# A change to a kernel

A Trainium2 kernel in raw Bass. Each change is traced through the code before it is run; then its result is given, and at the end why.

## The inputs

From the reference program:

~~~python
kernel_name = 'mk_gnn_resnorm_d4_gnn_r16_df1ee5'
~~~

The reference program's inputs, by name, type and shape:

~~~text
x: float32 [6250, 128]
src: int32 [106250]
dst: int32 [106250]
edge_attr_128: float32 [106250, 128]
edge_attr_3: float32 [106250, 3]
L0_gnn_W: float32 [128, 128]
L0_gnn_attn_l: float32 [128]
L0_gnn_attn_r: float32 [128]
L1_gnn_global_feat: float32 [1, 128]
L1_gnn_W_c: float32 [384, 128]
L1_gnn_b_c: float32 [128]
L1_gnn_W1: float32 [128, 128]
L1_gnn_b1: float32 [128]
L1_gnn_W2: float32 [128, 128]
L1_gnn_b2: float32 [128]
L1_gnn_W3: float32 [128, 128]
L1_gnn_b3: float32 [128]
L2_gnn_W1: float32 [128, 128]
L2_gnn_as1: float32 [128]
L2_gnn_ad1: float32 [128]
L2_gnn_We1: float32 [3, 128]
L2_gnn_ae1: float32 [128]
L2_gnn_b1: float32 [128]
L2_gnn_g1: float32 [128]
L2_gnn_be1: float32 [128]
L2_gnn_W2: float32 [128, 128]
L2_gnn_as2: float32 [128]
L2_gnn_ad2: float32 [128]
L2_gnn_We2: float32 [3, 128]
L2_gnn_ae2: float32 [128]
L2_gnn_b2: float32 [128]
L2_gnn_g2: float32 [128]
L2_gnn_be2: float32 [128]
L2_gnn_W3: float32 [128, 128]
L2_gnn_as3: float32 [128]
L2_gnn_ad3: float32 [128]
L2_gnn_We3: float32 [3, 128]
L2_gnn_ae3: float32 [128]
L2_gnn_b3: float32 [128]
L2_gnn_g3: float32 [128]
L2_gnn_be3: float32 [128]
L3_gnn_W1: float32 [5, 128, 128]
L3_gnn_b1: float32 [5, 128]
L3_gnn_W2: float32 [5, 128, 128]
L3_gnn_b2: float32 [5, 128]
L3_gnn_bn1_g: float32 [5, 128]
L3_gnn_bn1_b: float32 [5, 128]
L3_gnn_bn2_g: float32 [5, 128]
L3_gnn_bn2_b: float32 [5, 128]
L3_gnn_bn3_g: float32 [5, 128]
L3_gnn_bn3_b: float32 [5, 128]
~~~

## The kernel

This version passes the check below. Parts that the changes do not touch are left out, as marked.

~~~python
from contextlib import ExitStack
import concourse.bass as bass
from concourse import mybir
F32 = mybir.dt.float32
BF16 = mybir.dt.bfloat16
F16 = mybir.dt.float16
F32R = mybir.dt.float32r
I32 = mybir.dt.int32
ALU = mybir.AluOpType
ACT = mybir.ActivationFunctionType
AX = mybir.AxisListType
P = 128
N = 6250
E = 106250
D = 128
NB = -(-N // P)
GB = 5
NBP = -(-NB // (2 * GB)) * 2 * GB
NP = NBP * P
W = 4
TE = W * P
T = -(-E // TE)
TP = T + 1
U = 16
NG = 8
RT = 16
TG = 1
NTG = RT // TG
TITER = T // RT
assert T % RT == 0
K = -(-(T + NB - 1) // U) * U
KJ = -(-K // P)
KP = KJ * P
KW = KP * W
KS = KP + 2 * U
KT = K + U + 8
AHEAD = 3
# ... lines 38 to 43 stand in the diff
RUN = 16
NV = -(-(W * T) // RUN)
NH = 3
PAIR = 2
C = D + 4
DEN, FS, MAX, ER = 0, 1, D + 1, D + 2
R = D + 1
RC = D + 2
CH = 400
NCH = NP // CH
MASKED = 1.0e30
EMPTY = 5.0e29
EPS = 1e-5
GIN = 5
L1U = 8
ET = W * T
DUMP = NB * P
BINS = NB + 1
HT = ET // 2
ABOVE = 2.0 ** 18
PIECE = 11
assert BINS <= 64 and ET * P < ABOVE
RG = 4
LATE = 12
NT = 5
WD = 504
NWIN = -(-(NB * P) // WD)
NKEY = NB * NWIN
AT = -(-E // P)
SU = 16
STREAMS = 2
PASSES = 3
AK = STREAMS * PASSES * K
assert AK >= AT + NKEY - 1
AJ = -(-AK // P)
assert AJ * P == AK
PER = STREAMS * K
DROP = NB * P * NWIN
assert NV * RUN == ET and NV % 2 == 0
DW = 6
DC = 4 * WD
GS = 4
GROUPS = -(-NB // GS)
XE = 3
X0 = 2 * GROUPS - 2
assert X0 + -(-NB // XE) + 2 < NB
PAD_DST = NBP * P
L2VECS = ("b", "g", "be")
GVECS = ("b1", "b2", "bn1_g", "bn1_b", "bn2_g", "bn2_b", "bn3_g", "bn3_b")
def build(nc, a, out):
    ctx = ExitStack()
    with ctx:
        pe, dve, act, pool, sp = nc.tensor, nc.vector, nc.scalar, nc.gpsimd, nc.sync
        def sb(name, cols, dt=F32, parts=P):
            return ctx.enter_context(nc.sbuf_tensor(name, [parts, cols], dt))
        def dram(name, shape, dt=F32):
            return nc.dram_tensor(name, shape, dt).ap()
        src_pad = dram("src_pad", (TP, TE), I32)
# ... lines 102 to 107 stand in the diff
        sums_t = dram("sums_t", (P, NP))
        by_src = dram("by_src", (ET * P, RC))
        counts = dram("counts", ((NB + 1) * P * NWIN, WD), F16)
        adj = counts.rearrange("(i p w) c -> i p (w c)", p=P, w=NWIN)
        of_steps = dram("of_steps", (2, P, AK))
        step_rows = dram("step_rows", (2, AK), I32)
        joint = dram("joint", (1, 1))
        joint_at = dram("joint_at", (1, 1), I32)
        sorted_ids = dram("sorted_ids", (ET, 2 * P))
        X = sb("x_nodes", NBP * D)
        XTa = sb("xT_a", NP)
        XTb = sb("xT_b", NP)
        ident = sb("ident", P)
        ident_b = sb("ident_b", P, BF16)
        ones = sb("ones", P)
        iota_p = sb("iota_p", 1)
        iota_row = sb("iota_row", P)
        Wst = sb("w_static", 8 * D)
        vec = sb("vectors", 128)
        aff = sb("affine", 2)
        base_col = sb("bin_start", 1)
        stat = sb("stats", 6 * 4 * (NBP // (2 * GB)))
        small = sb("small", 64)
        aloop = sb("aloop", 3)
        rows5 = [sb(f"rows5_{h}", GB * D) for h in range(2)]
        Wcur = sb("w_cur", D + 2)
        cur = sb("cur", 4)
        step_col = sb("step_col", KJ)
        run_dst = sb("run_dst", 1)
        er0 = sb("er_0", NBP)
        step_idx = sb("step_idx", KJ, I32)
        gat_only = ctx.enter_context(ExitStack())
        def gsb(name, cols, dt=F32, parts=P):
            return gat_only.enter_context(nc.sbuf_tensor(name, [parts, cols], dt))
        S = gsb("state", NBP * C)
        dve_tab = gsb("dve_table", 3 * KT, I32, 1)
        act_tab = gsb("act_table", 2 * KT, I32, 1)
        pe_tab = gsb("pe_table", KT, I32, 1)
        freetab = gsb("free_table", T // TG, I32, 1)
        fresh = gsb("new_block", KP)
        src_cols = gsb("src_cols", ET)
        dst_cols = gsb("dst_cols", ET)
        Wext = gsb("w_ext", 4 * (D + 2))
        src_idx = gsb("src_idx", ET, I32)
        extra = gsb("extra_counts", NV * NBP, F16)
        staging = gsb("gat_stage", 2 * GB * RC)
# ... lines 154 to 165 stand in the diff
        um = [XTa[:, (8 + i) * MC:(9 + i) * MC] for i in range(4)]
        pt = [XTb[:, i * MC:(i + 1) * MC] for i in range(8)]
        pw = [XTb[:, 8 * MC + i * TE:8 * MC + (i + 1) * TE] for i in range(4)]
        PS = ctx.enter_context(nc.psum_tensor("ps", [P, 8 * 512], F32))
        src_steps, dst_steps = src_cols[:, 0:PER + STREAMS], dst_cols[:, 0:PER + STREAMS]
        window_ids = src_cols[:, PER:PER + WD // 2].bitcast(mybir.dt.int16)
        evicted = [al_cols[:, i * WD // 2:(i + 1) * WD // 2].bitcast(F16) for i in range(2 * STREAMS)]
        node1 = [Wst[:, i * P:(i + 1) * P].bitcast(BF16) for i in range(4)]
        carry = Wst[:, 4 * P:5 * P].bitcast(F16)
        node2 = [staging[:, i * WD // 2:(i + 1) * WD // 2].bitcast(BF16) for i in range(2 * STREAMS)]
        keep_tab, at_tab = (rows5[i][0:1, :].bitcast(I32) for i in range(2))
        assert 2 * STREAMS * WD // 2 <= KW and PER + 2 * U <= GB * D and PER + WD // 2 <= ET
        pos = S[:, 0:ET].bitcast(I32)
        node_ids = XTb[:, NP - 3328:NP].bitcast(mybir.dt.int16)
        def bank(i, cols=512):
            return PS[:, i * 512:i * 512 + cols]
        sems = {}
        for name in ("chain", "load", "load2", "store", "stage", "mm", "evac", "out",
                     "s_ready", "bcast", "old_max", "masked", "weights", "transposed",
                     "pw_ready", "product", "summed", "leaky", "act_a", "act_b", "m_ready",
                     *[f"rows{g}" for g in range(NTG)], *[f"got{g}" for g in range(NTG)], "tiles",
                     *[f"dl{g}" for g in range(NG)], "fetched", "stats", "added", "eq", "eq2", "ranked", "open", "memset", "room",
                     *[f"ld{h}" for h in range(NT)], *[f"st{h}" for h in range(RG)],
                     *[f"kept{h}" for h in range(NH)]):
            sems[name] = ctx.enter_context(nc.semaphore(name))
        sem_list = list(sems.values())
        q = sems
        sem_range = range(min(s.num for s in sem_list), max(s.num for s in sem_list) + 1)
        assert len(sem_range) == len(sem_list)
        def end_phase(pool_dmas=()):
            for name, count in pool_dmas:
                pool.wait_ge(q[name], count)
            if pool_dmas:
                pool.dma_reset(sem_range)
            nc.all_engine_barrier(sems_to_clear=sem_range)
        def settled(eng):
            eng.sem_inc(q["open"], 1)
        class Serial:
            def __init__(self):
# ... lines 205 to 235 left out
        s(pool, lambda: pool.affine_select(out=ident[:, :], in_=ident[:, :], compare_op=ALU.not_equal,
                                           fill=1.0, base=0, pattern=[[-1, P]], channel_multiplier=1))
        s(pool, lambda: pool.iota(iota_p[:, :], pattern=[[0, 1]], base=0, channel_multiplier=1,
# ... lines 239 to 248 left out
        pad_i = XTb[0:1, 0:TE * TP - E].bitcast(I32)
        dump_i = XTb[0:1, 2048:2048 + TE * TP - E].bitcast(I32)
# ... lines 251 to 265 left out
        n_pad = 3 * (TE * TP - E)
        load(row(flat(ea3_pad)[3 * E:]), XTa[0:1, 0:n_pad])
        tail0 = (ET // L1U - 1) * L1U * P
        load(tail_rows[0:E - tail0, :], a["edge_attr_128"][tail0:E, :])
        left = L1U * P - (E - tail0)
# ... lines 271 to 304 left out
        with nc.allow_non_contiguous_dma(reason="vectors laid along partitions"):
            for i, (dst, src) in enumerate(loads):
                (sp, act)[i % 2].dma_start(dst, src).then_inc(q["load"], 16)
            run_i = XTb[0:NV, 2047:2048].bitcast(I32)
            sp.dma_start(run_i, col(a["dst"][0:E:RUN * P])).then_inc(q["load"], 16)
            firsts = XTb[0:1, 1024:1024 + T].bitcast(I32)
            sp.dma_start(firsts, row(a["dst"][0:1 + (T - 1) * TE:TE])).then_inc(q["load"], 16)
# ... lines 312 to 331 left out
        BC, SLOT, NEED = range(3)
# ... lines 333 to 335 left out
        change = XTb[0:1, 3072:3072 + KP]
# ... lines 337 to 343 left out
        s(dve, lambda: dve.tensor_copy(run_dst[0:NV, :], run_i))
# ... lines 345 to 361 left out
        def by_tile(j, to, pad):
            n = min(P, T - j * P)
            return sp, lambda: sp.dma_start(to[0:n, j * TE:(j + 1) * TE], pad[j * P:j * P + n, :]), 16
        s.together(*[by_step(j, *x) for j in range(KJ) for x in ((dstR, dst_pad, TE), (eaR, ea3_pad, 3 * TE))],
# ... lines 366 to 369 left out
        s.together(*[(dve, lambda j=j, v=dlocR[:, j * TE:(j + 1) * TE]: dve.tensor_scalar(
            v, v, b128[:, j:j + 1], None, ALU.subtract)) for j in range(KJ)])
        s(dve, lambda: dve.tensor_copy(dlocB, dlocR))
        s.together((sp, lambda: sp.dma_start(dloc_rows[0:KP, :].rearrange("(j p) e -> p j e", p=P),
                                             dlocB.rearrange("p (j e) -> p j e", e=TE)), 16),
                   (sp, lambda: sp.dma_start(dloc_rows[KP:KP + NG, :], dlocB[0:NG, 0:TE]), 16))
# ... lines 376 to 382 left out
        s(dve, lambda: dve.tensor_copy(src_cols[:, :], alR[:, 0:ET]))
        s(dve, lambda: dve.tensor_copy(src_idx[:, :], alR[:, 0:ET]))
        s(dve, lambda: dve.tensor_copy(dlocR, dstT))
        to_cols(dlocR, alR)
        s(dve, lambda: dve.tensor_copy(dst_cols[:, :], alR[:, 0:ET]))
        again = XTa[:, 0:ET - RUN]
        s(dve, lambda: dve.tensor_tensor(again, alR[:, RUN:ET], alR[:, 0:ET - RUN], ALU.is_equal))
        s(dve, lambda: dve.scalar_tensor_tensor(dst_cols[:, RUN:], again, 0.25, dst_cols[:, RUN:], ALU.mult, ALU.add))
# ... lines 391 to 398 left out
        steptab = XTb[0:1, 0:3 * KP].bitcast(I32)
        s.together(*[(sp, lambda r=r, o=r * KP: sp.dma_start(
            steptab[:, o:o + KP].rearrange("a (j p) -> a j p", p=P),
            rows5[0][r * KJ:(r + 1) * KJ, 0:P].bitcast(I32)), 16) for r in range(3)])
        rowtab = lambda r, o, n=K: steptab[:, r * KP + o:r * KP + o + n]
# ... lines 404 to 414 left out
        s(dve, lambda: dve.tensor_scalar(change, change, MASKED / C, None, ALU.mult))
        s(pe, lambda: pe.matmul(PS[:, 0:KP], ones[0:1, :], change, start=True, stop=True))
        s(dve, lambda: dve.tensor_copy(fresh[:, :], PS[:, 0:KP]))
# ... lines 418 to 421 left out
        for l in range(3):
            w0 = VB[f"We{l}0"]
            s(pe, lambda: pe.matmul(PS[:, 3 * l:3 * l + 3], vcol(f"ae{l}").to_broadcast([P, P]),
# ... lines 425 to 445 left out
        def positions():
            size = HT
            hits = [XTa[:, i * size:(i + 1) * size] for i in range(15)] + \
                [XTb[:, i * size:(i + 1) * size] for i in range(15)] + \
                [ring[:, i * size:(i + 1) * size] for i in range(20)]
            hit = [v.bitcast(BF16) for v in hits]
            assert len(hit) >= BINS
# ... lines 453 to 457 left out
            count, cum = S[:, ET:2 * ET], S[:, 5 * KW:5 * KW + ET]
            whole = count.bitcast(I32)
            pieces = S[:, 5 * KW + ET:5 * KW + ET + HT].bitcast(F16)
            best = S[:, 0:ET]
# ... lines 462 to 482 left out
            def matrices():
                s.together((dve, lambda: dve.tensor_scalar(lower, iota_row[:, :], iota_p[:, :], None, ALU.is_gt)),
                           (dve, lambda: dve.tensor_scalar(below[:, 0:64], iota_row[:, 0:64], iota_p[:, :], None, ALU.is_gt)),
                           (dve, lambda: dve.tensor_scalar(below[:, 64:P], iota_row[:, 0:64], iota_p[:, :], None, ALU.is_gt)),
# ... lines 487 to 490 left out
            def bin_starts():
# ... lines 492 to 494 left out
                s(pe, lambda: pe.matmul(PS[:, 1024:1025], below[0:64, :], cum[0:64, ET - 1:ET], start=True, stop=True))
# ... lines 496 to 503 left out
            def rank_bins():
                s.wait(pe)
                for b in range(BINS):
                    if b >= 4:
                        pe.wait_ge(q["summed"], b - 3)
                    for h in range(2):
                        to = PS[:, b % 4 * 1024 + h * 512:b % 4 * 1024 + h * 512 + HT]
                        pe.matmul(to, earlier, hit[b][:, h * HT:(h + 1) * HT], start=True, stop=False)
                        m = pe.matmul(to, choose[:, b:b + 1].to_broadcast([P, P]), pieces[:, h * HT:(h + 1) * HT],
# ... lines 513 to 535 left out
                s(dve, lambda: dve.tensor_copy(dst.rearrange("p (j k w) -> p j w k", j=KJ, w=W),
                                               PS[:, 2048:2048 + KW].rearrange("p (j w k) -> p j w k", j=KJ, w=W)))
            for l in range(3):
                for c in range(3):
                    v = eaR.rearrange("p (n c) -> p n c", c=3)[:, :, c]
                    w = vl[:, 3 * l + c:3 * l + c + 1]
                    if c == 0:
                        s(dve, lambda: dve.tensor_scalar(alR, v, w, None, ALU.mult))
                    else:
                        s(dve, lambda: dve.scalar_tensor_tensor(alR, v, w, alR, ALU.mult, ALU.add))
                to_cols(alR, al_cols[:, (l + 1) * KW:(l + 2) * KW])
            s(dve, lambda: dve.memset(al_cols[:, 0:KW], 0.0))
        def extra_counts(s):
            at, block = XTa[:, 3072:3072 + ET], XTa[:, 3072 + ET:3072 + 2 * ET]
            whole = XTa[:, 3072 + 2 * ET:3072 + 3 * ET].bitcast(I32)
            room = 3072 + 2 * ET
            size = P + NBP
            one = [XTa[:, room + i * size // 2:room + (i + 1) * size // 2].bitcast(BF16) for i in range(8)]
            off = [XTa[:, room + 4 * size + i * size:room + 4 * size + (i + 1) * size] for i in range(2)]
            whole = XTa[:, 3072 + 2 * ET:3072 + 3 * ET].bitcast(I32)
            s(dve, lambda: dve.tensor_copy(whole, src_cols[:, :]))
            s(dve, lambda: dve.tensor_scalar(whole, whole, 7, None, ALU.logical_shift_right))
            s(dve, lambda: dve.tensor_copy(block, whole))
            s(dve, lambda: dve.scalar_tensor_tensor(at, block, -float(P), src_cols[:, :], ALU.mult, ALU.add))
            s(dve, lambda: dve.tensor_scalar(block, block, 1.0, None, ALU.add))
            s(dve, lambda: dve.tensor_copy(whole, dst_cols[:, :]))
            same = XTa[:, 3072 + 3 * ET:3072 + 4 * ET]
            s(dve, lambda: dve.tensor_copy(same, whole))
            s(dve, lambda: dve.tensor_tensor(same, dst_cols[:, :], same, ALU.is_gt))
            s(dve, lambda: dve.tensor_tensor(block, block, same, ALU.mult))
            s(dve, lambda: dve.tensor_scalar(block, block, -1.0, 1.0, ALU.mult, ALU.add))
            s(dve, lambda: dve.tensor_scalar(at, at, -1.0, None, ALU.mult))
            def make(v):
                if v == 0:
                    s.wait(act)
                if v >= 8:
                    act.wait_ge(q["product"], v - 7)
                act.activation(off[v % 2][:, 0:P], iota_row[:, :], ACT.Abs, bias=at[:, v:v + 1])
                act.activation(off[v % 2][:, P:size], iota_row[:, 0:NBP], ACT.Abs, bias=block[:, v:v + 1]
                               ).then_inc(q["act_a"], 1)
# ... lines 576 to 581 stand in the diff
            for v in range(ET):
                r = v // RUN
                if v % RUN == 0 and r >= 4:
                    pe.wait_ge(q["evac"], r - 3)
                pe.wait_ge(q["eq"], v + 1)
# ... lines 587 to 592 stand in the diff
            n = ET // L1U
            rows_of = a["edge_attr_128"]
            tiled = lambda v: v.rearrange("(t p) f -> p t f", p=P)
            s = Serial()
            number_nodes(s)
            for g in range(n):
                b = g % RG
                if g == RG:
                    edge_scores(s)
                    source_steps(s)
                    make = extra_counts(s)
                src = rows_of[g * L1U * P:(g + 1) * L1U * P, :] if g < n - 1 else tail_rows
                for eng in (sp, act):
# ... lines 606 to 611 stand in the diff
                    for v in range((g - LATE) * ET // (n - LATE), (g - LATE + 1) * ET // (n - LATE)):
                        make(v)
                pool.wait_ge(q[f"ld{b}"], 16 * (g // RG + 1))
                pool.wait_ge(q["stage"], 2 * (g + 1))
                settled(pool)
                for u in range(L1U):
                    pool.indirect_dma_start(by_src[:, :],
# ... lines 619 to 624 stand in the diff
                m = min(512, n - o)
                s(pe, lambda: pe.matmul(PS[:, o:o + m], ones[0:1, :], row[:, o:o + m], start=True, stop=True))
            count_below(s, n, ids, out)
        def count_below(s, n, ids, out):
            for j in range(out.shape[1]):
                s(dve, lambda: dve.tensor_scalar(XTa[:, 0:n], PS[:, 0:n], ids[:, j:j + 1], 0.0, ALU.is_le, ALU.add,
                                                 accum_out=out[:, j:j + 1]))
        def to_rows(s, cols, n, kj, tabs, dt=I32):
            s(pe, lambda: pe.transpose(PS[0:n * kj, 1024:1024 + P], cols, ident[:, :]))
            s(dve, lambda: dve.tensor_copy(rows5[0][0:n * kj, 0:P].bitcast(dt), PS[0:n * kj, 1024:1024 + P]))
            s.together(*[(sp, lambda r=r: sp.dma_start(tabs[r].rearrange("a (j p) -> a j p", p=P),
                                                       rows5[0][r * kj:(r + 1) * kj, 0:P].bitcast(dt)), 16)
                         for r in range(n)])
        def mod(s, out, src, tmp, k, factor):
            s(dve, lambda: dve.tensor_copy(tmp, src))
            s(dve, lambda: dve.tensor_scalar(tmp, tmp, k - 1, None, ALU.bitwise_and))
            s(dve, lambda: dve.tensor_copy(out, tmp))
            s(dve, lambda: dve.tensor_scalar(out, out, float(factor), None, ALU.mult))
        def number_nodes(s):
            rows = [(XTa if o < 3 else XTb)[:, o % 3 * 1664:(o % 3 + 1) * 1664] for o in range(4)]
            s.together((pool, lambda: pool.iota(step_col[:, :], pattern=[[P, KJ]], base=0, channel_multiplier=1,
                                                allow_small_or_imprecise_dtypes=True)),
                       *[(pool, lambda o=o, v=v: pool.iota(v, pattern=[[1, 1664]], base=o * 1664, channel_multiplier=0,
                                                           allow_small_or_imprecise_dtypes=True))
                         for o, v in enumerate(rows)])
            s.together(*[(dve, lambda o=o, v=v: dve.tensor_copy(node_ids[:, o * 1664:(o + 1) * 1664], v))
                         for o, v in enumerate(rows)])
        def source_steps(s):
            kc, tc, bc = step_col[:, :], XTb[:, 8:8 + KJ], XTb[:, 16:16 + KJ]
            ti = XTb[:, 32:32 + KJ].bitcast(I32)
            tabR = XTb[:, 64:64 + 5 * KJ]
            r = lambda i: tabR[:, i * KJ:(i + 1) * KJ]
            starts, ends = XTb[:, 128:128 + T], XTb[:, 1024:1024 + T]
            s(dve, lambda: dve.tensor_copy(starts, node_ids[:, 0:T]))
            s(dve, lambda: dve.tensor_scalar(ends, starts, float(TE), base_col[:, :], ALU.mult, ALU.is_ge))
            s(pe, lambda: pe.matmul(PS[:, 0:T], ones[0:NB + 1, :], ends[0:NB + 1, :], start=True, stop=True))
            s(dve, lambda: dve.tensor_scalar(ends, PS[:, 0:T], 1.0, float(NB - 1), ALU.subtract, ALU.min))
            s(dve, lambda: dve.memset(ends[:, 0:1], 0.0))
            s(dve, lambda: dve.tensor_tensor(starts, starts, ends, ALU.add))
# ... lines 664 to 676 left out
            to_rows(s, tabR, 5, KJ, [XTa[0:1, i * KS + U:i * KS + U + KP].bitcast(I32) for i in range(5)])
# ... lines 678 to 685 left out
            s(dve, lambda: dve.tensor_copy(XTa[0:1, o + RG:o + T // RG].bitcast(I32),
                                           starts[0:1, RG:T - 3 * RG:RG]))
        def adjacency_steps():
# ... lines 689 to 756 left out
            for c, cols in enumerate((src_cols, dst_cols)):
                s.together(*[(pe, lambda g=g, n=min(P, ET - g * P): pe.transpose(
                    PS[0:n, g * P:(g + 1) * P], cols[:, g * P:g * P + n], ident[:, :])) for g in range(full + 1)])
                s.together((dve, lambda: dve.tensor_copy(ids[:, 0:full, c * P:(c + 1) * P],
                                                         PS[:, 0:full * P].rearrange("p (g c) -> p g c", c=P))),
                           (dve, lambda: dve.tensor_copy(ids[0:ET - full * P, full, c * P:(c + 1) * P],
                                                         PS[0:ET - full * P, full * P:(full + 1) * P])))
            s.together((sp, lambda: sp.dma_start(sorted_ids[0:full * P, :].rearrange("(g p) c -> p g c", p=P),
                                                 ids[:, 0:full, :]), 16),
                       (sp, lambda: sp.dma_start(sorted_ids[full * P:ET, :], ids[0:ET - full * P, full, :]), 16))
# ... lines 767 to 770 left out
            for c in range(2):
                v = of_step[:, :, c * P:(c + 1) * P]
                s(dve, lambda: dve.tensor_tensor(
                    v, v, r(c).rearrange("p (j a) -> p j a", a=1).to_broadcast([P, AJ, P]), ALU.subtract))
# ... lines 775 to 813 left out
        def feature_to_node(src, t, c, func, scale, shift):
            pe.sem_inc(q["mm"], 2 * GB)
            dve.sem_inc(q["evac"], 2)
            with act.Fori(0, HALF) as it:
                for h in range(2):
                    act.wait_ge(q["mm"], it * (2 * GB) + (h + 1) * GB)
                    act.activation(rows5[h][:, :], src[:, bass.ds((it * 2 + h) * (GB * P), GB * P)],
                                   func, bias=shift, scale=scale).then_inc(q["stage"], 1)
# ... lines 822 to 829 left out
        def linear(src, w, dst, bias, func=None, scale=None, shift=None, second=None, norm=None):
            if func is not None:
                with act.Fori(0, NCH // 2) as it:
                    for h in range(2):
                        act.wait_ge(q["mm"], it * 2 + h + 1)
                        act.activation(rows5[h][:, 0:CH], src[:, bass.ds((it * 2 + h) * CH, CH)], func,
                                       bias=shift, scale=scale).then_inc(q["stage"], 1)
# ... lines 837 to 871 left out
        def stats_of(src, i, size, n, done, count):
            dve.wait_ge(q[done], count)
            settled(dve)
            dve.bn_stats(stat[:, bass.ds(i * 6, 6)], src[:, bass.ds(i * size, n)]).then_inc(q["stats"], 1)
# ... lines 876 to 887 left out
        def relu_norm(src, gamma, beta):
            width_of = lambda w: min(WD, NB * P - w * WD)
            for w in range(NWIN):
                v = src[:, w * WD:w * WD + width_of(w)]
                act.activation(v, v, ACT.Relu, bias=aff[:, 1:2], scale=aff[:, 0:1]).then_inc(q["stage"], 1)
# ... lines 893 to 896 left out
        def conv_out(bias, gamma, beta):
# ... lines 898 to 905 left out
            def stage(it, h):
                dve.wait_ge(q["mm"], it * (2 * GB) + (h + 1) * GB)
                settled(dve)
                dve.tensor_tensor(rows5[h][:, :].rearrange("p (b c) -> p b c", c=D), group_src(S, C)(it * 2 + h),
                                  w[:, bass.ds((it * 2 + h) * GB, GB)].rearrange("p (b a) -> p b a", a=1)
                                  .to_broadcast([P, GB, D]), ALU.mult).then_inc(q["stage"], 1)
# ... lines 912 to 936 left out
        def layer_norm():
            st = XTa[:, 0:6 * NBP]
            v = st.rearrange("p (b c) -> p b c", c=6)
# ... lines 940 to 946 left out
            def stats(g):
                for i in range(LU):
                    dve.bn_stats(st[:, 6 * i:][:, bass.ds(g * (6 * LU), 6)], X[:, i * D:][:, bass.ds(g * (LU * D), D)]
# ... lines 950 to 973 left out
            with act.Fori(0, own // LU) as g:
                for i in range(LU):
                    act.activation(at(X, i, g, D), at(X, i, g, D), ACT.Identity, bias=at(shift, i, g, 1),
                                   scale=at(rstd, i, g, 1))
# ... lines 978 to 982 left out
        def project(keep):
# ... lines 984 to 989 left out
            for h in range(2):
                sp.sem_inc(q[f"st{h}"], 16)
            def stage(g, h):
                act.wait_ge(q["mm"], g + 1)
                act.activation(rows5[h][:, :], XTa[:, bass.ds(g * (GB * P), GB * P)],
                               ACT.Identity, bias=aff[:, 1:2], scale=aff[:, 0:1]).then_inc(q["stage"], 1)
            def rows_out(it, h):
                act.wait_ge(q["mm"], it * 2 + h + 3)
                act.wait_ge(q[f"st{h}"], it * 16 + 16)
# ... lines 999 to 1022 left out
            with dve.Fori(0, HALF) as it:
                for h in range(2):
                    dve.wait_ge(q["out"], (it * 2 + h) * 2 + 6)
                    for b0, n in ((0, 3), (3, GB - 3)):
                        o = h * 1024 + b0 // 3 * 512
                        v = PS[:, o:o + n * W2].rearrange("p (b c) -> p b c", c=W2)
                        st = S[:, bass.ds((it * 2 + h) * (GB * C) + b0 * C, n * C)] \
                            .rearrange("p (b c) -> p b c", c=C)
                        if keep:
                            dve.tensor_copy(st[:, :, FS:FS + D], v[:, :, 0:D])
                            dve.tensor_scalar(st[:, :, MAX:MAX + 1], v[:, :, D:D + 1], cur[:, 3:4], None, ALU.add)
                            to = st[:, :, ER:ER + 1]
# ... lines 1035 to 1038 left out
            with sp.Fori(0, HALF) as it:
                for h in range(2):
                    sp.wait_ge(q["out"], (it * 2 + h) * 2 + 6)
                    sp.dma_start(gat_rows[bass.ds((it * 2 + h) * (GB * P), GB * P), :]
                                 .rearrange("(b p) f -> p b f", p=P),
                                 gst[h].rearrange("p (b c) -> p b c", c=RC)).then_inc(q[f"st{h}"], 16)
            for h in range(2):
                sp.wait_ge(q[f"st{h}"], 16 * HALF + 16)
# ... lines 1047 to 1088 left out
        def keep_pair(eng, begin, n):
            h = n % NH
            eng.wait_ge(q[f"rows{h}"], 16 * PAIR * W * (n // NH + 1))
            eng.dma_start(gathered[begin // PAIR + n, :, :], held[h]).then_inc(q[f"kept{h}"], 16)
# ... lines 1093 to 1096 left out
        def gather_first_layer(begin, end):
            first, pairs = begin // PAIR, (end - begin) // PAIR
            assert begin % PAIR == 0 and end % PAIR == 0
            each = PAIR * W
            for n in range(pairs):
                h = n % NH
                if n >= NH:
                    pool.wait_ge(q[f"kept{h}"], 16 * (n // NH))
                for u in range(each):
                    i = first_tile(first + n) * W + u
                    pool.indirect_dma_start(held[h][:, u * RC:(u + 1) * RC], None, gat_rows[:, :],
                                            bass.IndirectOffsetOnAxis(src_idx[:, i:i + 1], 0)
                                            ).then_inc(q[f"rows{h}"], 16)
            return [(f"kept{h}", 16 * ((pairs + NH - 1 - h) // NH)) for h in range(NH)]
        def stream_first_layer():
            direct = [g for g in range(RT) if not is_stored(g)]
            assert RT % (2 * PAIR) == 0 and SOON <= RT
# ... lines 1114 to 1159 left out
        NODE, COL, BLOCK = range(3, 6)
        LIMIT = {BC: (0, NB * C), SLOT: (0, (RT - 1) * W * RC), NEED: (1, T), NODE: (0, NB * P), COL: (0, ET - W),
# ... lines 1162 to 1186 left out
        def gat_edges(al0, streamed=False, turn=None):
# ... lines 1188 to 1195 left out
            node_row = window_ids[:, 0:P].rearrange("p (a n) -> p a n", a=1).to_broadcast([P, STREAMS, P])
# ... lines 1197 to 1213 left out
            def make_nodes(n, u, have):
                if have(2):
                    dve.wait_ge(q["added"], n * STREAMS - STREAMS)
                dve.tensor_tensor(node1[u % 4].rearrange("p (x n) -> p x n", n=P), node_row,
                                  src_steps[:, u * STREAMS:][:, bass.ds((n - u) * STREAMS, STREAMS)]
                                  .rearrange("p (x a) -> p x a", a=1).to_broadcast([P, STREAMS, P]), ALU.is_equal)
# ... lines 1220 to 1235 left out
            def evict_counts(n, u, have):
                for x in range(STREAMS):
                    act.wait_ge(q["added"], n * STREAMS + x + 1)
                    if have(2):
                        act.wait_ge(q[f"st{u % 2 * STREAMS + x}"], (n - u) * 8 + u // 2 * 16)
                    act.activation(evicted[u % 2 * STREAMS + x], tile(x), ACT.Copy).then_inc(q["out"], 1)
            def store_counts(n, u, later):
                for x in range(STREAMS):
                    act.wait_ge(q["out"], n * STREAMS + x + 1)
                    act.dma_start(counts[bass.ds(store_at[later % 2 * STREAMS + x], P, step=NWIN), :],
                                  evicted[u % 2 * STREAMS + x]).then_inc(q[f"st{u % 2 * STREAMS + x}"], 16)
            def pe_body(n, u, have, look):
                if have(0):
                    pe.wait_ge(q["s_ready"], n + 1)
                    if have(wide_scores):
                        pe.wait_ge(q["masked"], n + 1 - wide_scores)
                    for w in range(W):
                        m = pe.transpose(spread(u)[:, w * P:(w + 1) * P],
                                         s_col[u % 4][:, w:w + 1].to_broadcast([P, P]), ident[:, :])
                    m.then_inc(q["bcast"], 1)
                if have(7):
                    v = (u - 7) % U
                    pe.wait_ge(q["pw_ready"], n - 6)
                    if have(9):
                        pe.wait_ge(q["summed"], n - 8)
                    for w in range(W):
                        m = pe.matmul(bank(BO + v % 2, R), pw[v % 4][:, w * P:(w + 1) * P],
                                      ring[:, w * RC:][:, bass.ds(look(SLOT, -PE_LAG), R)], start=w == 0, stop=w == W - 1)
                    m.then_inc(q["product"], 1)
                if have(5):
                    v = (u - 5) % U
                    pe.wait_ge(q["weights"], n - 4)
                    for w in range(W):
                        m = pe.transpose(bank(BP + v % 2)[:, w * P:(w + 1) * P], pt[v % 8][:, w * P:(w + 1) * P],
                                         ident[:, :])
                    m.then_inc(q["transposed"], 1)
                if have(0) and not streamed:
                    add_counts(n, u, have)
            def scores(n, u, slot):
                dve.wait_ge(q["fetched"], n + 1)
                el = ring[:, RC - 1:][:, bass.ds(slot, W, step=RC)]
                dve.tensor_tensor(s_col[u % 4][:, :], el, al_cols[:, u * W:][:, bass.ds((n - u) * W + al0, W)], ALU.add
                                  ).then_inc(q["s_ready"], 1)
            def next_max(n, u, look):
                dve.scalar_tensor_tensor(sm[(u + 1) % 8][:, TE + 1:TE + 2], sm[u % 8][:, TE:TE + 1],
# ... lines 1281 to 1300 stand in the diff
                    v = (u - 8) % U
                    st = S[:, bass.ds(look(BC, -DVE_LAG), R)]
                    dve.wait_ge(q["product"], n - 7)
                    if have(9):
                        dve.wait_ge(q["summed"], n - 8)
                    dve.scalar_tensor_tensor(st, st, pt[v % 8][:, TE + 1:TE + 2], bank(BO + v % 2, R),
                                             ALU.mult, ALU.add).then_inc(q["summed"], 1)
                if have(1):
                    w = um[(u - 1) % 4]
                    dve.wait_ge(q["act_a"], n)
                    dve.scalar_tensor_tensor(w, w, 0.2, w, ALU.mult, ALU.min).then_inc(q["leaky"], 1)
                if have(0):
# ... lines 1313 to 1324 stand in the diff
                    scores(i, i, slot)
                dve.tensor_scalar(sm[0][:, TE + 1:TE + 2], S[:, MAX:MAX + 1], 1.0, None, ALU.mult
                                  ).then_inc(q["old_max"], 1)
            def act_body(n, u, have, look):
                if have(0):
                    if not have(1):
                        act.wait_ge(q["tiles"], AHEAD)
                        act.sem_inc(q["fetched"], AHEAD)
                    act.wait_ge(q["tiles"], look(NEED, AHEAD))
                    act.sem_inc(q["fetched"], 1)
                    act.wait_ge(q["masked"], n + 1)
                    if have(4):
# ... lines 1337 to 1343 stand in the diff
                    if have(10):
                        act.wait_ge(q["product"], n - 9)
                    act.activation(pw[v % 4], bank(BP + v % 2, TE), ACT.Copy).then_inc(q["pw_ready"], 1)
                if have(2):
                    v = (u - 2) % U
                    act.wait_ge(q["leaky"], n - 1)
                    if have(10):
                        act.wait_ge(q["summed"], n - 9)
                    act.activation(pt[v % 8], um[v % 4], ACT.Exp, bias=um[v % 4][:, TE:TE + 1], scale=-1.0
                                   ).then_inc(q["weights"], 1)
                if not streamed and u % 2 == 0 and (have(0) or have(1)):
                    store_at[:] = rows_of(act, 2 * U, 2 * STREAMS, at_tab, n, DROP + NWIN - 1)
                if have(1) and not streamed:
# ... lines 1357 to 1366 stand in the diff
            pipeline(dve, dve_body, DVE_LAG, dve_tab, DVE_ROWS, 1, dve_first)
            pipeline(act, act_body, ACT_LAG, act_tab, ACT_ROWS, 1)
            if not streamed:
                for i in range(2 * STREAMS):
                    act.wait_ge(q[f"st{i}"], 16 * K // 2)
            for g in range(NG):
                act.wait_ge(q[f"dl{g}"], 16 * (K // NG + (g < NG - 1)))
            end_phase(rows_done)
        def source_sums():
            dve.memset(S[:, :], 0.0).then_inc(q["memset"], 1)
            dve.wait_ge(q["memset"], 1)
            K2 = T + NB - 1
            tab = lambda r: XTa[0:1, r * KS:(r + 1) * KS].bitcast(I32)
            fr = XTa[0:1, 5 * KS:5 * KS + T // RG].bitcast(I32)
            sum_rows = [(NODE, 0), (COL, 0), (NEED, 0), (BLOCK, -2)]
            eqs = [XTb[:, i * TE:(i + 1) * TE] for i in range(4)]
            group = RG * W * RC
            seen = [sp.alloc_register(f"seen{i}") for i in range(1)]
            def load(g, h, done=None):
                if done is not None:
                    sp.wait_ge(q["product"], done)
                    sp.wait_ge(q["stage"], g * 2 - 6)
                sp.dma_start(ring[:, h * group:(h + 1) * group].rearrange("p (t c) -> p t c", c=RC),
                             by_src[bass.ds(g * (RG * TE), RG * TE), :].rearrange("(t p) c -> p t c", p=P)
                             ).then_inc(q[f"ld{h}"], 16)
            for h in range(RG):
                load(h, h)
            loads, pairs = T // RG, (EARLY - FIRST) // PAIR
            kept_now = 0
            for g in range(RG, loads):
                sp.load(seen, fr[0:1, g:g + 1])
                load(g, g % RG, counts_of(sp, seen)[0])
                while kept_now < pairs and (kept_now + 1) * (loads - RG - 4) <= (g - RG - 2) * pairs:
                    keep_pair(sp, FIRST, kept_now)
                    kept_now += 1
            for n in range(kept_now, pairs):
                keep_pair(sp, FIRST, n)
            with act.Fori(0, T // RT) as it:
                for h in range(RG):
                    act.wait_ge(q[f"ld{h}"], it * 16 + 16)
                    v = ring[:, h * group:(h + 1) * group].rearrange("p (t c) -> p t c", c=RC)
                    for o, to in ((D, src_cols), (D + 1, dst_cols)):
                        act.activation(to[:, bass.ds((it * RG + h) * (RG * W), RG * W)], v[:, :, o], ACT.Copy
# ... lines 1410 to 1418 left out
            def dve_body(n, u, have, look):
                if have(0):
# ... lines 1421 to 1423 left out
                    dve.tensor_tensor(
                        eqs[u % 4].rearrange("p (w n) -> p w n", n=P),
                        node_ids[:, bass.ds(look(NODE, 0), P)].rearrange("p (a n) -> p a n", a=1).to_broadcast([P, W, P]),
                        src_cols[:, bass.ds(look(COL, 0), W)].rearrange("p (w a) -> p w a", a=1).to_broadcast([P, W, P]),
                        ALU.is_equal).then_inc(q["eq"], 1)
                if have(2):
                    v = (u - 2) % SU
                    st = S[:, bass.ds(look(BLOCK, -2), D)]
# ... lines 1432 to 1434 left out
                    dve.tensor_tensor(st, st, bank(v % 4, D), ALU.add).then_inc(q["summed"], 1)
# ... lines 1436 to 1439 left out
        def second_layer(l, following):
# ... lines 1441 to 1448 left out
            def rectify(w):
                if w >= 2:
                    act.wait_ge(q["mm"], w - 1)
                act.activation(rows5[w % 2][:, 0:width_of(w)], XTa[:, w * WD:w * WD + width_of(w)], ACT.Relu,
                               bias=aff[:, 1:2], scale=aff[:, 0:1]).then_inc(q["stage"], 1)
# ... lines 1454 to 1486 left out
        def aggregate(l, first):
# ... lines 1488 to 1543 left out
            def rectify(g):
# ... lines 1545 to 1547 left out
                act.activation(rows5[g % 2][:, 0:n], XTb[:, g * GS * P:g * GS * P + n], ACT.Copy if first else ACT.Relu,
                               **({} if first else dict(bias=aff[:, 1:2], scale=aff[:, 0:1]))).then_inc(q["stage"], 1)
# ... lines 1550 to 1589 left out
            def extras_split():
                rest, top = rows5[0][0:NV, 0:D], rows5[0][0:NV, D:2 * D]
                part = lambda i: V3[0:NV, i * D:(i + 1) * D]
                dve.wait_ge(q["bcast"], 1)
                s(dve, lambda: dve.tensor_copy(top, sums[0:NV, D:2 * D]))
                s(dve, lambda: dve.tensor_tensor(rest, sums[0:NV, 0:D], top, ALU.add))
# ... lines 1596 to 1628 left out
            def extra_sums(e):
                if e == 0:
                    pe.wait_ge(q["evac"], GROUPS)
                m = pe.matmul(sums, extra_r[:, e * NV:e * NV + P], H2[:, e * 2 * D:(e + 1) * 2 * D], start=e == 0,
# ... lines 1633 to 1650 left out
            def pe_program():
                turn_group(0)
                turn_group(1)
                for n in range(2 * NB):
# ... lines 1655 to 1662 left out
                    if n % NB == NB - 1:
                        for w in parts[n // NB]:
                            for x in range(3):
                                m = pe.matmul(bank_of(w), V3[0:NV, x * D:(x + 1) * D],
                                              run_hit[0:NV, w * WD:w * WD + width_of(w)], start=False, stop=x == 2)
# ... lines 1668 to 1693 left out
        def divide_state():
# ... lines 1695 to 1698 left out
            s(dve, lambda: dve.tensor_tensor(Sf, Sf,
                                             den.rearrange("p (b a) -> p b a", a=1).to_broadcast([P, NBP, D]),
# ... lines 1701 to 1764 left out
        kept_extra = XTa[:, 0:NV * NBP].bitcast(F32)
# ... lines 1766 to 1768 left out
        s.together((dve, lambda: dve.tensor_copy(kept_extra.rearrange("p (b c) -> p c b", c=NV),
                                                 extra[:, :].rearrange("p (c b) -> p c b", b=NBP))),
                   (act, lambda: act.dma_start(share, joint[:, :].to_broadcast([P, 1])), 16),
# ... lines 1772 to 1787 left out
        wide_extra = NB * NV + P - NV
# ... lines 1789 to 1796 left out
        assert DW * WD + 2 * tile1 <= NP
        s = Serial()
        for o in range(0, NB * P, NB * P // 2):
            s(pool, lambda: pool.iota(XTb[:, 0:NB * P // 2], pattern=[[1, NB * P // 2]], base=o, channel_multiplier=0,
                                      allow_small_or_imprecise_dtypes=True))
            s(dve, lambda: dve.tensor_scalar(run_hit[0:NV, o:o + NB * P // 2], XTb[0:NV, 0:NB * P // 2],
                                             run_dst[0:NV, :], None, ALU.is_equal))
        s(dve, lambda: dve.memset(XTa[:, NB * NV:wide_extra], 0.0))
# ... lines 1805 to 1819 left out
        S = sb("last_state", NBP * C)
# ... lines 1821 to 1846 left out
~~~

## The check

Each version is built for the chip and then run in the instruction-level simulator with its race detector on. The run must end, and the outputs must be finite and agree with the reference within bounds. A version can fail by a data race, a semaphore race, a deadlock, NaN or inf, wrong values, a read of memory that it has not written, or a refusal by the build. The simulator fills memory that was never written with NaN and refuses most reads of bytes that still belong to an earlier tile.

## Change 1, to the kernel above

~~~diff
--- before.py
+++ after.py
@@ -38,6 +38,8 @@
 PE_LAG, DVE_LAG, ACT_LAG = 7, 8, 6
 SOON = 3
 assert KT >= AHEAD + DVE_LAG + K
+MS, MADE = 4, 3
+assert (KP + NG) % MS == 0 and MADE * MS >= NG
 FIRST = 14
 EARLY = 86
 STORED = T // 2
@@ -102,6 +104,7 @@
         dst_pad = dram("dst_pad", (TP, TE), I32)
         ea3_pad = dram("ea3_pad", (TP, TE * 3))
         dloc_rows = dram("dloc_rows", (KP + NG, TE), BF16)
+        mask_rows = dram("mask_rows", (KP + NG, P, TE), BF16)
         tail_rows = dram("tail_rows", (L1U * P, D))
         gat_rows = dram("gat_rows", (NP, RC))
         gathered = dram("gathered_0", (T // PAIR, P, PAIR * W * RC))
@@ -154,12 +157,12 @@
         gst = [staging[:, h * GB * RC:(h + 1) * GB * RC] for h in range(2)]
         al_cols = gsb("al_cols", 4 * KW + AHEAD * W)
         ring = gsb("ring", RT * W * RC)
-        rows_mask = gsb("rows_mask", (NG + 4) * TE // 2)
-        dl = [rows_mask[:, g * TE // 2:(g + 1) * TE // 2].bitcast(BF16) for g in range(NG)]
-        mask = [rows_mask[:, (NG + g) * TE // 2:(NG + g + 1) * TE // 2].bitcast(BF16) for g in range(4)]
+        rows_mask = gsb("rows_mask", MADE * MS * TE // 2)
+        mask = [rows_mask[:, g * TE // 2:(g + 1) * TE // 2].bitcast(BF16) for g in range(NG)]
+        made = [rows_mask[:, i * MS * TE // 2:(i + 1) * MS * TE // 2].bitcast(BF16) for i in range(MADE)]
         size = PAIR * W * RC
         held = [staging[:, 0:size], rows_mask[:, 0:size], rows_mask[:, size:2 * size]]
-        assert len(held) == NH and 2 * size <= (NG + 4) * TE // 2
+        assert len(held) == NH and 2 * size <= MADE * MS * TE // 2
         s_col = [gsb(f"s_col{i}", W) for i in range(4)]
         MC = TE + 2
         sm = [XTa[:, i * MC:(i + 1) * MC] for i in range(8)]
@@ -576,6 +579,8 @@
                 act.wait_ge(q["act_a"], v + 1)
                 act.activation(one[v % 8], off[v % 2], ACT.Relu, bias=1.0, scale=-1.0).then_inc(q["eq"], 1)
             for r in range(NV):
+                for i in range(r * NMADE // NV, (r + 1) * NMADE // NV):
+                    make_masks(i)
                 dve.wait_ge(q["product"], (r + 1) * RUN)
                 dve.tensor_copy(extra[:, r * NBP:(r + 1) * NBP], PS[:, r % 4 * 512:r % 4 * 512 + NBP]
                                 ).then_inc(q["evac"], 1)
@@ -587,6 +592,23 @@
                 pe.matmul(PS[:, r % 4 * 512:r % 4 * 512 + NBP], one[v % 8][:, 0:P], one[v % 8][:, P:size],
                           start=v % RUN == 0, stop=v % RUN == RUN - 1).then_inc(q["product"], 1)
             return make
+        NMADE = (KP + NG) // MS
+        def load_numbers(i):
+            b = i % MADE
+            if i >= MADE:
+                sp.wait_ge(q[f"st{b}"], 16 * (i // MADE))
+            sp.dma_start(made[b].rearrange("p (s e) -> p s e", e=TE),
+                         dloc_rows[i * MS:(i + 1) * MS, :].rearrange("(a s) e -> a s e", a=1)
+                         .to_broadcast([P, MS, TE])).then_inc(q[f"dl{b}"], 16)
+        def make_masks(i):
+            b = i % MADE
+            dve.wait_ge(q[f"dl{b}"], 16 * (i // MADE + 1))
+            dve.tensor_scalar(made[b], made[b], iota_p[:, :], MASKED, ALU.not_equal, ALU.mult).then_inc(q["m_ready"], 1)
+        def store_masks(i):
+            b = i % MADE
+            sp.wait_ge(q["m_ready"], i + 1)
+            sp.dma_start(mask_rows[i * MS:(i + 1) * MS, :, :].rearrange("s p e -> p s e"),
+                         made[b].rearrange("p (s e) -> p s e", e=TE)).then_inc(q[f"st{b}"], 16)
         def sort_rows():
             group = L1U * RC
             buf = lambda b: ring[:, b * group:(b + 1) * group].rearrange("p (t c) -> p t c", c=RC)
@@ -606,6 +628,10 @@
                     if g >= RG:
                         eng.wait_ge(q[f"rows{b}"], 16 * L1U * (g // RG))
                 sp.dma_start(buf(b)[:, :, 0:D], tiled(src)).then_inc(q[f"ld{b}"], 16)
+                if 0 <= g - LATE < NMADE:
+                    load_numbers(g - LATE)
+                if 0 <= g - LATE - 1 < NMADE:
+                    store_masks(g - LATE - 1)
                 for o, t in ((D, src_cols), (D + 1, dst_cols)):
                     act.activation(buf(b)[:, :, o], t[:, g * L1U:(g + 1) * L1U], ACT.Copy).then_inc(q["stage"], 1)
                 if g >= LATE:
@@ -619,6 +645,8 @@
                                             bass.IndirectOffsetOnAxis(pos[:, g * L1U + u:g * L1U + u + 1], 0),
                                             ring[:, b * group + u * RC:b * group + (u + 1) * RC], None
                                             ).then_inc(q[f"rows{b}"], 16)
+            for b in range(MADE):
+                sp.wait_ge(q[f"st{b}"], 16 * len(range(b, NMADE, MADE)))
             end_phase([(f"rows{b}", 16 * L1U * (n // RG)) for b in range(RG)])
         def count_until(s, row, n, ids, out):
             for o in range(0, n, 512):
@@ -1281,20 +1309,16 @@
                                          fresh[:, u:][:, bass.ds(n - u, 1)],
                                          S[:, MAX:][:, bass.ds(look(BC, 1), 1)],
                                          ALU.add, ALU.min).then_inc(q["old_max"], 1)
-            def make_mask(n, u):
-                g = u % NG
-                dve.wait_ge(q[f"dl{g}"], (n - u) * (16 // NG) + 16 * (u // NG + 1))
-                dve.tensor_scalar(mask[u % 4], dl[g], iota_p[:, :], MASKED, ALU.not_equal,
-                                  ALU.mult).then_inc(q["m_ready"], 1)
             def dve_body(n, u, have, look):
                 m = sm[u % 8]
                 if have(0):
-                    dve.wait_ge(q["m_ready"], n + 1)
+                    g = u % NG
+                    dve.wait_ge(q[f"dl{g}"], (n - u) * (16 // NG) + 16 * (u // NG + 1))
                     dve.wait_ge(q["bcast"], n + 1)
                     dve.wait_ge(q["old_max"], n + 1)
                     settled(dve)
                     dve.tensor_tensor_reduce(out=m[:, 0:TE], in0=spread(u)[:, 0:TE],
-                                             in1=mask[u % 4], scale=1.0,
+                                             in1=mask[g], scale=1.0,
                                              scalar=m[:, TE + 1:TE + 2], op0=ALU.add, op1=ALU.min,
                                              accum_out=m[:, TE:TE + 1]).then_inc(q["masked"], 1)
                 if have(8):
@@ -1313,12 +1337,9 @@
                     scores(n + AHEAD, u + AHEAD, look(SLOT, AHEAD))
                     dve.wait_ge(q["masked"], n + 1)
                     next_max(n, u, look)
-                    make_mask(n + 2, u + 2)
                     if not streamed:
                         make_nodes(n + 1, (u + 1) % U, lambda d: have(d - 1))
             def dve_first(slots):
-                make_mask(0, 0)
-                make_mask(1, 1)
                 if not streamed:
                     make_nodes(0, 0, lambda d: d == 0)
                 for i, slot in enumerate(slots):
@@ -1337,7 +1358,7 @@
                         act.wait_ge(q["weights"], n - 3)
                     act.activation(um[u % 4], sm[u % 8], ACT.Identity, bias=S[:, ER:][:, bass.ds(look(BC, 0), 1)]
                                    ).then_inc(q["act_a"], 1)
-                    load_dl(n + NG - 1, (u + NG - 1) % NG)
+                    load_mask(n + NG - 1, (u + NG - 1) % NG)
                 if have(6):
                     v = (u - 6) % U
                     act.wait_ge(q["transposed"], n - 5)
@@ -1357,10 +1378,11 @@
                     store_counts(n - 1, (u - 1) % U, u)
                 if have(0) and not streamed:
                     evict_counts(n, u, have)
-            def load_dl(n, g):
-                act.dma_start(dl[g], dloc_rows[bass.ds(n, 1), :].to_broadcast([P, TE])).then_inc(q[f"dl{g}"], 16)
+            def load_mask(n, g):
+                act.dma_start(mask[g], mask_rows[bass.ds(n, 1), :, :].rearrange("a p e -> (a p) e")
+                              ).then_inc(q[f"dl{g}"], 16)
             for g in range(NG - 1):
-                load_dl(g, g)
+                load_mask(g, g)
             if not streamed:
                 load_steps()
             pipeline(pe, pe_body, PE_LAG, pe_tab, PE_ROWS, 4)
~~~

### Trace

1. The hunks, in order.
 - Constants `MS, MADE = 4, 3` and an assert.
 - New DRAM tensor `mask_rows` of (KP + NG, P, TE) BF16.
 - `rows_mask` is recut: `mask` becomes 8 slots, `made` becomes 3 buffers of 4 steps, and `dl` is gone.
 - The DVE loop of `extra_counts` gains `make_masks(i)`.
 - New `load_numbers` (SP, semaphores `dl0..2`), `make_masks` (DVE, `m_ready`) and `store_masks` (SP, `st0..2`).
 - In `sort_rows`, SP gains a load of numbers and a store of masks per trip, and three waits at the end.
 - In `gat_edges`, `make_mask` is removed, DVE waits on `dl{g}` and reads `mask[g]`, and the ACT queue loads masks from `mask_rows`.

2. Constants. P = 128, N = 6250, so NB = 49 and NBP = 50. T = 208, K = 256, KP = 256, NG = 8. KP + NG = 264, and 264 % 4 = 0. MADE * MS = 12 >= 8. NMADE = 66. The new `rows_mask` is 3 * 4 * 512 / 2 = 3072 columns and the old was 12 * 256 = 3072, so SBUF does not grow. `held` needs 2 * 2 * 4 * 130 = 2080 columns, below 3072. ET = 832, RUN = 16, NV = 52, n = 832 / 8 = 104, RG = 4, LATE = 12.

3. Operands of the new instructions. `load_numbers` reads `dloc_rows[4i:4i+4, :]` with a partition broadcast into [P, 4, 512]. The source may repeat, and both sides are BF16, so no cast is asked of an SP queue. `make_masks` is a DVE `tensor_scalar` in place on BF16 in SBUF, with `iota_p` as a [P, 1] scalar. `store_masks` writes [s, p, e] viewed as [p, s, e], with the SBUF side taking partitions from dim 0. `dloc_rows` is written by the two earlier DMAs covering rows 0:KP and KP:KP+NG. These close.

4. Is `made[b]` reused safely? Load i waits `sp.wait_ge(q[f"st{b}"], 16 * (i // MADE))`. For i = 3 that is 16, the full count of store 0. DVE waits `dl{b}` for 16 * (i // 3 + 1), and SP waits `m_ready` for i + 1 before the store. Load i + 3 follows the finished store i, so only one DMA is in flight per semaphore. No race in the buffer.

5. Pace of the new SP work. In trip g of `sort_rows`, SP waits for `rows{b}` (g >= 4), issues the load of group g, then `load_numbers(g - 12)`, then `store_masks(g - 13)`. The last holds SP at `sp.wait_ge(q["m_ready"], i + 1)` with i = g - 13. SP's stream is in order, so the next row load is behind that wait. Mask i must therefore be made while SP stands in trip i + 13. Can DVE reach it?

6. DVE issues mask i in the run r with r*66//52 <= i < (r+1)*66//52. Before run r it has passed `dve.wait_ge(q["product"], (r + 1) * RUN)` of run r - 1, so it needs product >= 16r. Product v + 1 comes from the PE matmul of v, which waits `eq` >= v + 1, incremented by ACT in `make(v)`. ACT issues `make(v)` in trip g for v from (g-12)*832//92 to (g-11)*832//92, about nine a trip.

7. How far ahead of SP can ACT go? ACT in trip g' waits `rows{g'%4}` for 16 * 8 * (g' // 4), which includes the scatters of group g' - 4. Pool issues those after `ld{b}` for group g' - 4, which SP loads in trip g' - 4. With SP standing in trip G after its load of group G, ACT can complete trip G + 4 and no later one. So v stays below (G - 7)*832//92.

8. First trips. G = 13, i = 0: r = 0, no product needed. i = 1: 1*66//52 = 1, so it belongs to r = 1 and needs product 16. SP is in trip 14 and ACT may make 7*832//92 = 63 values. Passes.

9. Middle trip G = 27, i = 14: 11*66//52 = 13 and 12*66//52 = 15, so r = 11 and product 176 is needed. The limit is 20*832//92 = 180. Passes, with four to spare.

10. G = 28, i = 15: 12*66//52 = 792//52 = 15 and 13*66//52 = 16, so r = 12 and product 192 is needed. The limit is 21*832//92 = 189. `make(191)` lies in trip g' = 33, whose range is 189 to 198.

11. Is trip 33 of ACT reachable? It waits `rows1` >= 128 * 8 = 1024. Groups 1, 5, ..., 25 give seven times 128 = 896; the eighth is group 29. Pool's group 29 waits `ld1` >= 16 * 8, whose eighth increment is SP's load in trip 29. SP is in trip 28 at `m_ready` >= 16. DVE has made masks 0 to 14, so `m_ready` is 15, and it waits product >= 192 while PE can reach at most 189. The cycle SP -> DVE -> PE -> ACT -> Pool -> SP is closed.

12. Can another instruction break the cycle? `m_ready` is incremented in this phase only by `make_masks` in the printed lines, and the clear is in `end_phase`, later. Faster DMAs do not help, since every bound is a count. The shortage also grows: the last mask, i = 65, is in r = 51 and needs product 816, which ACT gives in trip 102, while SP would stand in trip 78. The old code had no SP wait in this loop on the DVE work behind `product`, so its product chain only trailed the sort.

13. The later phase. ACT loads mask n + 7 into slot (u + 7) % 8, last read by DVE at step n - 1. Before that, ACT waits `masked` >= n + 1, so the slot is free. The highest row used is 255 + 7 = 262, below 264. The `dl` counts are 16 * (K/8 + 1) for slots 0 to 6 and 16 * 32 for slot 7, matching the closing waits. DVE's removed `m_ready` wait went with its increments; the new wait on `dl{g}` orders the read. This part closes but is not reached.

14. Weighing. The buffers, shapes and the consumer side hold. The fault is the hang in `sort_rows`: SP's in-order wait for mask 15 in trip 28 needs product 192, while the loads issued so far allow 189. It follows from counts alone, on every schedule. Forecast: the version deadlocks there before any mask is consumed.

Verdict before the run: it deadlocks (chance of passing: 4 in 100).

### Result

The version deadlocked.

~~~text
DeadlockException: Deadlock detected!
simulate(): machine quiescent with 39 timeline(s) still parked — deadlock:
  core 0 I-1828: parked on SemWait { wait: SyncWait { sync_type: semaphore, id: 115, ant_name: Some("product"), wait_mode: sem_ge_imm, wait_value: Some(176), wait_reg: None }, receive_overhead_ns: 7 }
  core 0 I-2367: parked on SemWait { wait: SyncWait { sync_type: semaphore, id: 165, ant_name: Some("eq"), wait_mode: sem_ge_imm, wait_value: Some(172), wait_reg: None }, receive_overhead_ns: 29 }
[cut]
~~~

## Trying a fix

Step 11 found this cycle, but it closes two trips sooner. DVE parks at `product` >= 176, ahead of masks 13 and 14. SP in trip 26 needs mask 13, and 19*832//92 = 171 leaves PE at `eq` >= 172. DVE must make masks at the trip rate, 92 per 52 runs.

~~~diff
--- before.py
+++ after.py
@@ -580,5 +580,5 @@
                 act.activation(one[v % 8], off[v % 2], ACT.Relu, bias=1.0, scale=-1.0).then_inc(q["eq"], 1)
             for r in range(NV):
-                for i in range(r * NMADE // NV, (r + 1) * NMADE // NV):
+                for i in range(r * (ET // L1U - LATE) // NV, min(NMADE, (r + 1) * (ET // L1U - LATE) // NV)):
                     make_masks(i)
                 dve.wait_ge(q["product"], (r + 1) * RUN)
~~~

Mask i now needs `product` below (i + 1)*832/92, while SP in trip i + 13 leaves ACT room for (i + 6)*832//92. The new risk is DVE waiting on `dl{b}` before its copies: SP reaches trip i + 12 with values below (i - 4)*832/92, already behind that run. All 66 masks are still made once. A fault in the later phase, never reached so far, remains possible. Chance of passing: 83 in 100.

The patched version passed the check.

The run confirms that the patched version passes the check, consumer phase included; it was not run on a chip. The patch cures the hang by bringing masks forward: all are made by run 37, so the last 14 runs have none to mix in. "DVE must make masks at the trip rate" is too strong: SP could instead load and store the masks later, at DVE's old rate (not run); the loads must move too, since load i + 3 waits for store i. The lines printed show no second place to mend.

## Why change 1 failed

The deciding rule is from the code: an in-order stream must not wait for work that itself needs an instruction standing behind that wait. Here SP's wait stands in front of the row loads that, through Pool and ACT, feed the awaited DVE work. Before the change SP's loop had no wait on the DVE work behind `product`, so the product chain could trail the sort.

A chip would hang too (not run): the Trainium skill's page "Debugging Trainium Hangs" lists unsatisfiable semaphore waits as a cause.

The trace in hindsight. Step 7's bound decided it, with the kind of cycle found in step 11.

Step 9 is false in "Passes, with four to spare": mask 14 at trip 27 is never reached. Mask 13 is in the same run 11 and is due a trip earlier, where the limit is five short.

Step 11 is false in "DVE has made masks 0 to 14, so `m_ready` is 15": it has made 0 to 12, so `m_ready` is 13. Its "it waits product >= 192" should be 176, and SP stands in trip 26, not 28.

Step 14 repeats "SP's in-order wait for mask 15 in trip 28 needs product 192, while the loads issued so far allow 189"; the values are mask 13, trip 26, 176 and 171.

The patched version supports step 13's reading that the consumer side holds in the simulator.

To carry over. When a wait on another engine is put into an in-order stream that feeds that engine, directly or through others, compare the required count with the reachable count for every item, including each first item of a run, since rounding moves the first shortage.
